# A change to a kernel

A Trainium2 kernel in Tile for eight cores. Each change is traced through the code before it is run; then its result is given, and at the end why.

## The inputs

From the reference program:

~~~python
kernel_name = 'mk_adaln_d1_jaxref_r4_9a39cb'
~~~

The reference program's inputs, by name, type and shape, before any split over the cores:

~~~text
L0_attn_x: bfloat16 [2, 1024, 1024]
L0_attn_wq: bfloat16 [1024, 1024]
L0_attn_wk: bfloat16 [1024, 1024]
L0_attn_wv: bfloat16 [1024, 1024]
L0_attn_wo: bfloat16 [1024, 1024]
L0_ffn_W_base: bfloat16 [1024, 1024]
L0_ffn_b_base: bfloat16 [1024]
L0_ffn_W_gate: bfloat16 [8, 1024]
L0_ffn_W_thr: bfloat16 [1024]
L0_ffn_b_thr: bfloat16 [1]
L0_ffn_A_w: bfloat16 [8, 16, 1024]
L0_ffn_B_w: bfloat16 [8, 1024, 16]
L0_c: bfloat16 [2, 1024]
L0_wmod: bfloat16 [1024, 6144]
~~~

## The kernel

This version passes the check below.

~~~python
import ml_dtypes
import numpy as np
import concourse.bass as bass
from concourse import mybir
from concourse.libnrt import (
    PhysicalAddress,
    get_dma_mask_from_physical,
    logical_to_physical_core_id,
)
from concourse.kernels.custom_comms.mesh import (
    tile_mesh_allgather_device,
    tile_mesh_alltoall_device,
)
F32 = mybir.dt.float32
F16 = mybir.dt.float16
BF16 = mybir.dt.bfloat16
AF = mybir.ActivationFunctionType
OP = mybir.AluOpType
AX = mybir.AxisListType
GROUPS = [list(range(8))]
P = 128
NEG = -1.0e30
SCALE = 1.0 / float(np.sqrt(32.0))
def input_shard_spec():
    col4 = (None, ("core_a", "core_b"))
    return {
        "L0_attn_wq": col4,
        "L0_attn_wk": col4,
        "L0_attn_wv": col4,
        "L0_ffn_W_base": (("core_a", "core_b", "hbm"), None),
        "L0_ffn_B_w": (None, ("core_a", "core_b", "hbm"), None),
    }
def _tables():
    inv = 1.0 / 10000.0 ** (np.arange(0, 32, 2).astype(np.float32) / 32.0)
    f = np.outer(np.arange(1024), inv).astype(np.float32)
    j = np.arange(P) % 32
    cosT = np.cos(f)[:, j // 2].T
    sinT = np.sin(f)[:, j // 2].T * np.where(j % 2 == 0, -1.0, 1.0)[:, None]
    perm = np.zeros((P, P))
    perm[np.arange(P) ^ 1, np.arange(P)] = 1.0
    cs = np.concatenate([cosT, sinT], axis=1).astype(np.float16)
    ip = np.concatenate([np.eye(P), perm], axis=1).astype(np.float16)
    k = np.arange(P)
    causal = np.concatenate(
        [
            np.where(k[None, :] > k[:, None], NEG, 0.0),
            np.where(k[:, None] > k[None, :], NEG, 0.0),
        ],
        axis=1,
    ).astype(ml_dtypes.bfloat16)
    sel = np.zeros((2, 10), np.float32)
    for c in range(8):
        sel[c % 2, c] = 1.0
    sel[:, 8:10] = np.eye(2)
    return cs, ip, causal, sel
def kernel(tc, ins, outs):
    nc = tc.nc
    x = ins["L0_attn_x"]
    wq, wk, wv, wo = (ins["L0_attn_" + n] for n in ("wq", "wk", "wv", "wo"))
    wmod, cin = ins["L0_wmod"], ins["L0_c"]
    W_base, b_base = ins["L0_ffn_W_base"], ins["L0_ffn_b_base"]
    W_gate, W_thr, b_thr = ins["L0_ffn_W_gate"], ins["L0_ffn_W_thr"], ins["L0_ffn_b_thr"]
    A_w, B_w = ins["L0_ffn_A_w"], ins["L0_ffn_B_w"]
    out = outs[0]
    cs_np, ip_np, causal_np, sel_np = _tables()
    cs_d = nc.inline_tensor(cs_np, name="cs_tab")
    ip_d = nc.inline_tensor(ip_np, name="ip_tab")
    causal_d = nc.inline_tensor(causal_np, name="causal_tab")
    sel_d = nc.inline_tensor(sel_np, name="sel_tab")
    pid = nc.sync.partition_id()
    with (
        tc.tile_pool(name="const", bufs=1) as cp,
        tc.tile_pool(name="work", bufs=2) as wp,
        tc.tile_pool(name="ps", bufs=1, space=bass.MemoryType.PSUM) as pp,
    ):
        nc.scalar.preload_act_table_set("natural_log_exp_and_others")
        NB = {"S": 2, "T": 3, "O": 1, "pj": 2}
        def psum(shape, dt, name, tag):
            return pp.tile(shape, dt, name=name, tag=tag, bufs=NB[tag])
        csm = cp.tile([16, P], BF16, name="csm")
        nc.sync.dma_start(out=csm[:], in_=cin[:, :].rearrange("b (k p) -> (b k) p", p=P))
        ip = cp.tile([P, 256], F16, name="ip")
        nc.scalar.dma_start(out=ip[:], in_=ip_d[:, :])
        ident, perm = ip[:, 0:128], ip[:, 128:256]
        wmA = cp.tile([P, 8, 256], BF16, name="wmA")
        nc.sync.dma_start(
            out=wmA[:],
            in_=wmod[:, bass.ds(pid * 256, 256)].rearrange("(k p) n -> p k n", p=P),
        )
        xt_all = cp.tile([P, 8, 1024], BF16, name="xt_all", tag="xog")
        xt = []
        xa = x[:, :, :].flatten_outer_dims()
        arow = nc.sync.snap((pid * 1024) & 1024)
        for i in range(8):
            t = xt_all[:, i, :]
            nc.sync.dma_start(out=t, in_=xa[bass.ds(arow + i * P, P), :])
            xt.append(t)
        w3 = {}
        for n, w in (("k", wk), ("q", wq)):
            w3[n] = cp.tile([P, 8, 256], BF16, name="w" + n)
            nc.sync.dma_start(out=w3[n][:], in_=w[:, :].rearrange("(k p) n -> p k n", p=P))
        sel = cp.tile([2, 3], F32, name="sel")
        nc.sync.dma_start(out=sel[:, 0:1], in_=sel_d[:, bass.ds(pid, 1)])
        nc.sync.dma_start(out=sel[:, 1:3], in_=sel_d[:, 8:10])
        cs = cp.tile([P, 2048], F16, name="cs")
        nc.sync.dma_start(out=cs[:], in_=cs_d[:, :])
        w3["v"] = cp.tile([P, 8, 256], BF16, name="wv")
        nc.sync.dma_start(out=w3["v"][:], in_=wv[:, :].rearrange("(k p) n -> p k n", p=P))
        causal = cp.tile([P, 256], BF16, name="causal")
        nc.sync.dma_start(out=causal[:], in_=causal_d[:, :])
        wbp = cp.tile([P, 1024], BF16, name="wbp")
        nc.sync.dma_start(out=wbp[:], in_=W_base[:, :])
        bwp = cp.tile([P, 8, 16], BF16, name="bwp")
        nc.sync.dma_start(out=bwp[:], in_=B_w[:, :, :].rearrange("e o r -> o e r"))
        wmB = cp.tile([P, 8, 512], BF16, name="wmB", tag="wmg")
        nc.sync.dma_start(
            out=wmB[:],
            in_=wmod[:, bass.ds(pid * 512 + 2048, 512)].rearrange("(k p) n -> p k n", p=P),
        )
        awp = cp.tile([P, 1024], BF16, name="awp")
        nc.sync.dma_start(out=awp[:], in_=A_w[:, :, :].rearrange("e r d -> (e r) d"))
        gt9 = cp.tile([9, 1024], BF16, name="gt9")
        nc.sync.dma_start(out=gt9[0:8, :], in_=W_gate[:, :])
        nc.sync.dma_start(out=gt9[8:9, :], in_=W_thr[:].unsqueeze(0))
        bthr = cp.tile([P, 1], BF16, name="bthr")
        nc.sync.dma_start(out=bthr[:], in_=b_thr[:].unsqueeze(0).broadcast_to([P, 1]))
        bb = cp.tile([1, 1024], BF16, name="bb")
        nc.sync.dma_start(out=bb[:], in_=b_base[:].unsqueeze(0))
        xres = []
        for t in range(2):
            r = cp.tile([P, 1024], BF16, name=f"xres{t}")
            for b in range(2):
                nc.sync.dma_start(
                    out=r[b * 64 : (b + 1) * 64, :],
                    in_=x[b, bass.ds(pid * 64 + t * 512, 64), :],
                )
            xres.append(r)
        identb = cp.tile([P, P], BF16, name="identb")
        nc.vector.tensor_copy(identb[:], ident)
        ones1 = cp.tile([1, P], BF16, name="ones1")
        nc.vector.memset(ones1[:], 1.0)
        eps = cp.tile([P, 1], F32, name="eps")
        nc.vector.memset(eps[:], 1e-5)
        QZ = [[[cp.tile([P, 512], F16, name=f"qz{h}{e}{s}") for s in range(2)] for e in range(2)] for h in range(2)]
        KZ = [[[cp.tile([P, 512], F16, name=f"kz{h}{g}{s}") for s in range(2)] for g in range(4)] for h in range(2)]
        MROW = [32, 0, 96, 64]
        for s in range(2):
            for h in range(2):
                for g in range(4):
                    nc.vector.memset(KZ[h][g][s][:], 0.0)
                    row = KZ[h][g][s][MROW[g] : MROW[g] + 1, :]
                    nc.scalar.activation(row, row, AF.Copy, bias=1.0)
        V = [cp.tile([P, 8, 33], F16, name=f"V{k}") for k in range(8)]
        for k in range(8):
            nc.gpsimd.memset(V[k][:, :, 32:33], 1.0)
        mx = [cp.tile([P, 4, P], F16, name=f"mx{i}") for i in range(2)]
        for i in range(2):
            nc.vector.memset(mx[i][:], 0.0)
        c32 = cp.tile([16, P], F32, name="c32")
        nc.scalar.activation(c32[:], csm[:], AF.Exp, scale=-1.0)
        nc.vector.tensor_scalar(c32[:], c32[:], 1.0, None, OP.add)
        nc.vector.reciprocal(c32[:], c32[:])
        c16s = cp.tile([16, P], F16, name="c16s")
        nc.vector.tensor_tensor(c16s[:], c32[:], csm[:], OP.mult)
        psc = psum([P, 16], F16, "psc", "pj")
        nc.tensor.transpose(psc[:], c16s[:], ident[:16, :16])
        cT = cp.tile([P, 2, 8], F16, name="cT")
        nc.vector.tensor_copy(cT[:], psc[:].rearrange("p (b k) -> p b k", b=2))
        psA = psum([2, 256], F32, "psA", "pj")
        for k in range(8):
            nc.tensor.matmul(psA[:], lhsT=cT[:, :, k], rhs=wmA[:, k, :], start=k == 0, stop=k == 7)
        rowA = cp.tile([2, 256], F32, name="rowA")
        nc.vector.tensor_copy(rowA[:], psA[:])
        allA = cp.tile([2, 8, 256], F32, name="allA", tag="allm")
        tile_mesh_allgather_device(tc, allA[:], rowA[:], "R p f -> S p R f", replica_groups=GROUPS)
        allA_f = allA[:].rearrange("p r f -> p (r f)")
        def ln_stats(src, n, tag):
            mv = wp.tile([P, n, 2], F32, name="mv" + tag, tag="mv" + tag)
            for i in range(n):
                st = wp.tile([P, 2, 6], F32, name="st", tag="st", bufs=4)
                for h in range(2):
                    nc.vector.bn_stats(st[:, h, :], src[i][:, h * 512 : (h + 1) * 512])
                nc.vector.bn_aggr(mv[:, i, :], st[:].rearrange("p a b -> p (a b)"))
            rs = wp.tile([P, n], F32, name="rs" + tag, tag="rs" + tag)
            nc.scalar.activation(rs[:], mv[:, :, 1], AF.Ln, bias=eps[:])
            nc.scalar.activation(rs[:], rs[:], AF.Exp, scale=-0.5)
            return mv, rs
        xh_all = cp.tile([P, 8, 1024], F16, name="xh_all", tag="xhwo")
        hT = [[cp.tile([P, 512], F16, name=f"hT{k}_{s}") for s in range(2)] for k in range(8)]
        def ln1(half):
            mv, rs = ln_stats(xt[half * 4 : half * 4 + 4], 4, "a")
            for i in range(4):
                nc.vector.tensor_scalar(
                    xh_all[:, half * 4 + i, :], xt[half * 4 + i], mv[:, i, 0:1], rs[:, i : i + 1],
                    OP.subtract, OP.mult,
                )
        def ln1_T(half, tags):
            res = []
            for kk in range(4):
                pst = psum([P, 2, 512], F16, "pst", tags[kk])
                for j in range(2):
                    for i in range(4):
                        nc.tensor.transpose(
                            pst[:, j, i * P : (i + 1) * P],
                            xh_all[:, half * 4 + i, (kk * 2 + j) * P : (kk * 2 + j + 1) * P], ident,
                        )
                res.append(pst)
            return res
        def ln1_evac(half, ps):
            for k in range(8):
                src, dst = ps[k // 2][:, k % 2, :], hT[k][half][:]
                if (k // 2) % 2 == 0:
                    nc.scalar.activation(
                        dst, src, AF.Identity, bias=modA[:, k : k + 1], scale=modA[:, 8 + k : 9 + k]
                    )
                else:
                    nc.vector.tensor_scalar(
                        dst, src, modA[:, 8 + k : 9 + k], modA[:, k : k + 1], OP.mult, OP.add
                    )
        ln1(0)
        ln1(1)
        t0 = ln1_T(0, ["S", "S", "T", "T"])
        psmA = psum([P, 16], F32, "psmA", "O")
        for i in range(16):
            nc.tensor.matmul(
                psmA[:, i : i + 1], lhsT=allA_f[:, i * P : (i + 1) * P], rhs=sel[:, 0:1],
                start=True, stop=True,
            )
        modA = cp.tile([P, 16], F32, name="modA")
        nc.vector.tensor_copy(modA[:, 0:8], psmA[:, 0:8])
        nc.vector.tensor_scalar(modA[:, 8:16], psmA[:, 8:16], 1.0, None, OP.add)
        ln1_evac(0, t0)
        t1 = ln1_T(1, ["T", "pj", "pj", "S"])
        ln1_evac(1, t1)
        wo_t = cp.tile([P, 8, 1024], BF16, name="wo_t", tag="xhwo")
        nc.sync.dma_start(out=wo_t[:], in_=wo[:, :].rearrange("(k p) n -> p k n", p=P))
        def qkv_half(s, hgs, tags, do_v):
            tl = slice(s * 512, (s + 1) * 512)
            tsin = slice(1024 + s * 512, 1536 + s * 512)
            nt = [0]
            def tag():
                nt[0] += 1
                return tags[nt[0] % len(tags)]
            for hg in hgs:
                r16s = {}
                for n in ("k", "q"):
                    ps = psum([P, 512], F32, "psq", tag())
                    for k in range(8):
                        nc.tensor.matmul(
                            ps[:], lhsT=w3[n][:, k, hg * P : (hg + 1) * P], rhs=hT[k][s][:],
                            start=k == 0, stop=k == 7,
                        )
                        if k % 4 == 3:
                            yield
                    r16 = wp.tile([P, 512], F16, name="r16", tag="r16", bufs=3)
                    nc.scalar.copy(r16[:], ps[:])
                    r16s[n] = r16
                for n in ("k", "q"):
                    r16 = r16s[n]
                    ps2 = psum([P, 512], F32, "psr", tag())
                    nc.tensor.matmul(ps2[:], lhsT=perm, rhs=r16[:], start=True, stop=True)
                    t1 = wp.tile([P, 512], F16, name="t1", tag="t1", bufs=2)
                    nc.gpsimd.tensor_tensor(t1[:], r16[:], cs[:, tl], OP.mult)
                    t2 = wp.tile([P, 512], F16, name="t2", tag="t2", bufs=2)
                    nc.vector.tensor_tensor(t2[:], ps2[:], cs[:, tsin], OP.mult)
                    if n == "q":
                        for e in range(2):
                            nc.vector.tensor_tensor(QZ[hg][e][s][:], t1[:], t2[:], OP.add)
                        for g in range(4):
                            nc.gpsimd.memset(QZ[hg][g % 2][s][MROW[g] : MROW[g] + 1, :], 0.0)
                    else:
                        for g in range(4):
                            rs_ = slice(32 * g, 32 * g + 32)
                            nc.vector.tensor_tensor(KZ[hg][g][s][rs_, :], t1[rs_, :], t2[rs_, :], OP.add)
                    yield
            if do_v:
                for i in range(4):
                    kt = s * 4 + i
                    ps = psum([P, 256], F32, "psv", tag())
                    for k in range(8):
                        nc.tensor.matmul(
                            ps[:], lhsT=hT[k][s][:, i * P : (i + 1) * P], rhs=w3["v"][:, k, :],
                            start=k == 0, stop=k == 7,
                        )
                    nc.scalar.copy(V[kt][:, :, 0:32], ps[:].rearrange("p (h d) -> p h d", h=8))
                    yield
        units = [(qb, hg, e) for qb in range(2) for hg in range(2) for e in range(2)]
        otok = [cp.tile([P, 4, 256], F16, name=f"otok{t}") for t in range(2)]
        osend = [cp.tile([P, 8, 2, 64], F16, name=f"osend{t}") for t in range(2)]
        def max_tiles(u):
            qb, hg, e = units[u]
            npart = qb + 1
            pm = wp.tile([P, 4, 2, 2], F32, name="pm", tag="pm", bufs=2)
            m = mx[u % 2]
            c0 = MROW[e]
            for qi in range(4):
                for part in range(npart):
                    diag = part == npart - 1
                    n = (qi + 1) * P if diag else 512
                    for i in range(2):
                        g = e + 2 * i
                        pss = psum([P, 512], F32, "pss", "S")
                        nc.tensor.matmul(
                            pss[:, :n], lhsT=QZ[hg][e][qb][:, qi * P : (qi + 1) * P],
                            rhs=KZ[hg][g][part][:, :n], start=True, stop=not diag,
                        )
                        if diag:
                            nc.tensor.matmul(
                                pss[:, n - P : n], lhsT=identb[:], rhs=causal[:, 0:P], start=False, stop=True
                            )
                        nc.vector.tensor_reduce(
                            pm[:, qi, i, part : part + 1] if npart > 1 else m[:, qi, MROW[g] : MROW[g] + 1],
                            pss[:, :n], AX.X, OP.max, negate=True,
                        )
                        yield
            if npart > 1:
                nc.vector.tensor_tensor(
                    m[:, :, c0 : c0 + 65 : 64], pm[:, :, :, 0], pm[:, :, :, 1], OP.min
                )
        def max_rows(u):
            qb, hg, e = units[u]
            other = 2 - 2 * e
            psm = psum([P, 512], F16, "psm", "S")
            for qi in range(4):
                nc.tensor.transpose(psm[:, qi * P : (qi + 1) * P], mx[u % 2][:, qi, :], ident)
            for i in range(2):
                r = MROW[e + 2 * i]
                nc.scalar.copy(QZ[hg][e][qb][r : r + 1, :], psm[r : r + 1, :])
        def exp_tiles(u):
            qb, hg, e = units[u]
            nk = qb * 4 + 4
            psO = psum([P, 4, 2, 33], F32, "psO", "O")
            pend = []
            def av(kt, pt):
                d = max(kt - qb * 4, 0)
                for qi in range(d, 4):
                    for i in range(2):
                        nc.tensor.matmul(
                            psO[:, qi, i, :], lhsT=pt[:, i, qi * P : (qi + 1) * P],
                            rhs=V[kt][:, hg * 4 + e + 2 * i, :],
                            start=kt == 0 and qi == 0 and i == 0,
                            stop=kt == nk - 1 and qi == 3 and i == 1,
                        )
            for kt in range(nk):
                d = kt - qb * 4
                lo = max(d, 0) * P
                pt = wp.tile([P, 2, 512], F16, name="pt", tag="pt", bufs=4)
                for i in range(2):
                    g = e + 2 * i
                    pT = psum([P, 512], F32, "pT", "T")
                    nc.tensor.matmul(
                        pT[:, lo:], lhsT=KZ[hg][g][kt // 4][:, (kt % 4) * P : (kt % 4 + 1) * P],
                        rhs=QZ[hg][e][qb][:, lo:], start=True, stop=d < 0,
                    )
                    if d >= 0:
                        nc.tensor.matmul(
                            pT[:, lo : lo + P], lhsT=identb[:], rhs=causal[:, P : 2 * P], start=False, stop=True
                        )
                    nc.scalar.activation(pt[:, i, lo:], pT[:, lo:], AF.Exp, scale=SCALE)
                    yield
                pend.append((kt, pt))
                if len(pend) > 1:
                    av(*pend.pop(0))
            av(*pend.pop(0))
            rec = wp.tile([P, 4, 2], F32, name="rec", tag="rec", bufs=2)
            nc.vector.reciprocal(rec[:], psO[:, :, :, 32])
            oo = otok[qb][:].rearrange("p q (h i c) -> p q h i c", h=4, i=2)[:, :, hg * 2 : hg * 2 + 2, e, :]
            nc.vector.tensor_tensor(
                oo, psO[:, :, :, 0:32], rec[:].unsqueeze(3).broadcast_to([P, 4, 2, 32]), OP.mult
            )
            if e == 1:
                psx = psum([P, 512], F16, "psx", "S")
                for qi in range(4):
                    nc.tensor.transpose(
                        psx[:, qi * P : (qi + 1) * P], otok[qb][:, qi, hg * P : (hg + 1) * P], ident
                    )
                nc.scalar.copy(
                    osend[qb][:, :, hg, :], psx[:].rearrange("p (s f) -> p s f", s=8)
                )
        wsh = cp.tile([P, 1152], BF16, name="wsh")
        AT = cp.tile([P, 8, 137], BF16, name="AT")
        wall = cp.tile([P, 8, 1152], BF16, name="wall")
        rowB = cp.tile([2, 1024], F32, name="rowB")
        gB = nc.dram_tensor("gB_scratch", [2, 8, 1024], F32)
        gbc = cp.tile([P, 2, 1024], F32, name="gbc", tag="wmg")
        allB = cp.tile([2, 4, 512], F32, name="allB", tag="allm")
        modB = cp.tile([P, 16, 2], F32, name="modB")
        def prep_share():
            for q4 in range(2):
                psw = psum([P, 512], BF16, "psw", "pj")
                for i in range(4):
                    k = q4 * 4 + i
                    nc.tensor.transpose(psw[:, i * P : (i + 1) * P], wbp[:, k * P : (k + 1) * P], identb[:])
                nc.scalar.copy(wsh[:, q4 * 512 : (q4 + 1) * 512], psw[:])
                yield
            psw = psum([P, P], BF16, "psw2", "pj")
            nc.tensor.transpose(psw[:], bwp[:].rearrange("p e r -> p (e r)"), identb[:])
            nc.scalar.copy(wsh[:, 1024:1152], psw[:])
            psB = psum([2, 512], F32, "psB", "pj")
            for k in range(8):
                nc.tensor.matmul(psB[:], lhsT=cT[:, :, k], rhs=wmB[:, k, :], start=k == 0, stop=k == 7)
            yield
            sgn = wp.tile([2, 512], F32, name="sgn", tag="sgn", bufs=1)
            nc.vector.tensor_copy(rowB[:, 0:512], psB[:])
            nc.vector.tensor_scalar(sgn[:], rowB[:, 0:512], 0.0, 2.0, OP.is_ge, OP.mult)
            nc.scalar.activation(rowB[:, 512:1024], rowB[:, 0:512], AF.Abs)
            nc.vector.tensor_scalar(rowB[:, 512:1024], rowB[:, 512:1024], 0.25, None, OP.max)
            nc.vector.scalar_tensor_tensor(
                rowB[:, 512:1024], sgn[:], -1.0, rowB[:, 512:1024], OP.add, OP.mult
            )
            tile_mesh_allgather_device(tc, gB[:, :, :], rowB[:], "R p f -> S p R f", replica_groups=GROUPS)
            nc.sync.dma_start(out=allB[:], in_=gB[:, 2:6, 0:512])
            for b in range(2):
                for j, r0 in ((0, 0), (1, 6)):
                    nc.sync.dma_start(
                        out=gbc[b * 64 : (b + 1) * 64, j, :].rearrange("p (r f) -> p r f", r=2),
                        in_=gB[b, r0 : r0 + 2, 512:1024].unsqueeze(0).broadcast_to([64, 2, 512]),
                    )
            tile_mesh_allgather_device(tc, wall[:], wsh[:], "R p f -> S p R f", replica_groups=GROUPS)
            yield
        def prep_local():
            for q4 in range(2):
                psw = psum([P, 512], BF16, "psw3", "pj")
                for i in range(4):
                    k = q4 * 4 + i
                    nc.tensor.transpose(psw[:, i * P : (i + 1) * P], awp[:, k * P : (k + 1) * P], identb[:])
                nc.scalar.copy(
                    AT[:, q4 * 4 : q4 * 4 + 4, 0:128], psw[:].rearrange("p (k n) -> p k n", k=4)
                )
                yield
            psw = psum([P, 8, 10], BF16, "psw4", "pj")
            for k in range(8):
                nc.tensor.transpose(psw[:, k, 0:9], gt9[:, k * P : (k + 1) * P], identb[:9, :9])
            nc.scalar.copy(AT[:, :, 128:137], psw[:, :, 0:9])
            yield
        def mod_cols():
            psmB = psum([P, 16, 2], F32, "psmB", "pj")
            for i in range(16):
                col = i * P
                nc.tensor.matmul(
                    psmB[:, i, :], lhsT=allB[:, col // 512, col % 512 : col % 512 + P], rhs=sel[:, 1:3],
                    start=True, stop=True,
                )
            nc.vector.tensor_copy(modB[:, 0:8, :], psmB[:, 0:8, :])
            nc.vector.tensor_scalar(modB[:, 8:16, :], psmB[:, 8:16, :], 1.0, None, OP.add)
            yield
        bthrn = cp.tile([P, 1], F32, name="bthrn")
        def exchange(t):
            orecv = cp.tile([P, 8, 2, 64], F16, name=f"orecv{t}")
            tile_mesh_alltoall_device(
                tc, orecv[:].rearrange("p r h f -> p r (h f)"),
                osend[t][:].rearrange("p s h f -> p s (h f)"), replica_groups=GROUPS,
            )
            return orecv
        def post(t, orecv):
            oc = wp.tile([P, 2, 8, 64], F16, name="oc", tag="oc", bufs=1)
            nc.vector.tensor_copy(oc[:].rearrange("p h r f -> p r h f"), orecv[:])
            x1 = wp.tile([P, 1024], F32, name="x1", tag="x1", bufs=1)
            add = nc.vector if t else nc.gpsimd
            st = wp.tile([P, 2, 6], F32, name="st2", tag="st2", bufs=2)
            for n in range(2):
                ps = psum([P, 512], F32, "psy", "pj")
                for r in range(4):
                    for hg in range(2):
                        nc.tensor.matmul(
                            ps[:], lhsT=oc[:, hg, 2 * r : 2 * r + 2, :].rearrange("p r f -> p (r f)"),
                            rhs=wo_t[:, r * 2 + hg, n * 512 : (n + 1) * 512],
                            start=r == 0 and hg == 0, stop=r == 3 and hg == 1,
                        )
                    if r == 1:
                        yield
                sl = slice(n * 512, (n + 1) * 512)
                nc.vector.tensor_tensor(x1[:, sl], ps[:], gbc[:, 0, sl], OP.mult)
                add.tensor_tensor(x1[:, sl], x1[:, sl], xres[t][:, sl], OP.add)
                nc.vector.bn_stats(st[:, n, :], x1[:, sl])
                yield
            mv = wp.tile([P, 2], F32, name="mv2", tag="mv2")
            nc.vector.bn_aggr(mv[:], st[:].rearrange("p a b -> p (a b)"))
            rs = wp.tile([P, 1], F32, name="rs2", tag="rs2")
            nc.scalar.activation(rs[:], mv[:, 1:2], AF.Ln, bias=eps[:])
            nc.scalar.activation(rs[:], rs[:], AF.Exp, scale=-0.5)
            xh = wp.tile([P, 1024], F16, name="xh2", tag="xh2", bufs=1)
            for n in range(2):
                sl = slice(n * 512, (n + 1) * 512)
                nc.vector.tensor_scalar(xh[:, sl], x1[:, sl], mv[:, 0:1], rs[:], OP.subtract, OP.mult)
            yield
            h2 = wp.tile([P, 8, P], F16, name="h2", tag="h2", bufs=1)
            for q4 in range(2):
                ps = psum([P, 4, P], F16, "psh", "pj")
                for i in range(4):
                    k = q4 * 4 + i
                    nc.tensor.transpose(ps[:, i, :], xh[:, k * P : (k + 1) * P], ident)
                for i in range(4):
                    k = q4 * 4 + i
                    for b in range(2):
                        src, dst = ps[:, i, b * 64 : b * 64 + 64], h2[:, k, b * 64 : b * 64 + 64]
                        if q4 or t == 0:
                            nc.scalar.activation(
                                dst, src, AF.Identity, bias=modB[:, k, b : b + 1],
                                scale=modB[:, 8 + k, b : b + 1],
                            )
                        else:
                            nc.vector.tensor_scalar(
                                dst, src, modB[:, 8 + k, b : b + 1], modB[:, k, b : b + 1],
                                OP.mult, OP.add,
                            )
                yield
            psa = psum([P, 137], F32, "psa", "S" if t == 0 else "T")
            for k in range(8):
                nc.tensor.matmul(psa[:], lhsT=h2[:, k, :], rhs=AT[:, k, :], start=k == 0, stop=k == 7)
            psf = []
            for n in range(2):
                sl = slice(n * 512, (n + 1) * 512)
                ps = psum([P, 4, P], F32, "psf", "pj" if t == 0 or n == 0 else "S")
                nc.tensor.matmul(ps[:], lhsT=ones1[:], rhs=bb[:, sl], start=True, stop=False)
                for k in range(8):
                    nc.tensor.matmul(
                        ps[:], lhsT=h2[:, k, :],
                        rhs=wall[:, n * 4 : n * 4 + 4, k * P : (k + 1) * P], start=False, stop=False,
                    )
                    if k == 3:
                        yield
                psf.append(ps)
                yield
            g1 = wp.tile([P, 8], F32, name="g1", tag="g1")
            m1 = wp.tile([P, 4], F32, name="m1", tag="m1")
            nc.vector.tensor_reduce(m1[:, 0:1], psa[:, 128:136], AX.X, OP.max, negate=True)
            nc.scalar.activation(g1[:], psa[:, 128:136], AF.Exp, bias=m1[:, 0:1])
            nc.scalar.activation(m1[:, 1:2], psa[:, 136:137], AF.Exp, bias=bthrn[:], scale=-1.0)
            nc.vector.reduce_sum(m1[:, 2:3], g1[:], AX.X)
            nc.vector.reciprocal(m1[:, 2:3], m1[:, 2:3])
            nc.vector.tensor_scalar(m1[:, 1:2], m1[:, 1:2], 1.0, None, OP.add)
            nc.vector.reciprocal(m1[:, 1:2], m1[:, 1:2])
            nc.vector.tensor_scalar(m1[:, 1:2], m1[:, 1:2], 0.125, None, OP.mult)
            nc.vector.tensor_scalar(g1[:], g1[:], m1[:, 2:3], m1[:, 1:2], OP.mult, OP.subtract)
            nc.vector.tensor_scalar(g1[:], g1[:], 0.0, None, OP.max)
            nc.vector.reduce_sum(m1[:, 3:4], g1[:], AX.X)
            nc.vector.tensor_scalar(m1[:, 2:3], m1[:, 3:4], 0.0, None, OP.is_equal)
            nc.vector.tensor_tensor(m1[:, 3:4], m1[:, 3:4], m1[:, 2:3], OP.add)
            nc.vector.reciprocal(m1[:, 3:4], m1[:, 3:4])
            nc.vector.tensor_scalar(g1[:], g1[:], m1[:, 3:4], 2.0, OP.mult, OP.mult)
            yield
            hw = wp.tile([P, 8, 16], F16, name="hw", tag="hw")
            nc.vector.tensor_tensor(
                hw[:], psa[:, 0:128].rearrange("p (e r) -> p e r", e=8),
                g1[:].unsqueeze(2).broadcast_to([P, 8, 16]), OP.mult,
            )
            pst = psum([P, P], F16, "psht", "S" if t == 0 else "T")
            nc.tensor.transpose(pst[:], hw[:].rearrange("p e r -> p (e r)"), ident)
            hwT = wp.tile([P, P], F16, name="hwT", tag="hwT")
            nc.scalar.copy(hwT[:], pst[:])
            yield
            o16 = wp.tile([P, 1024], BF16, name="o16", tag="o16", bufs=2)
            with tc.collective(replica_groups=GROUPS, shared_outs=[ogat[:]], sems=2, alternate_barrier_sems=True) as cc:
                for n in range(2):
                    sl = slice(n * 512, (n + 1) * 512)
                    ps = psf[n]
                    nc.tensor.matmul(
                        ps[:], lhsT=hwT[:], rhs=wall[:, n * 4 : n * 4 + 4, 1024:1152], start=False, stop=True
                    )
                    fo = wp.tile([P, 512], F32, name="fo", tag="fo", bufs=2)
                    nc.vector.tensor_tensor(fo[:], ps[:].rearrange("p a b -> p (a b)"), gbc[:, 1, sl], OP.mult)
                    add.tensor_tensor(o16[:, sl], fo[:], x1[:, sl], OP.add)
                    for arm in tc.SwitchCoreId([mybir.EngineType.Pool], n=128):
                        rank = arm.logical % 8
                        home = logical_to_physical_core_id(arm.logical - rank, arm.node_id_4)
                        to = PhysicalAddress.from_phys(home, node_id=arm.node_id_4)
                        cc.remote_dma(
                            ogat[:, rank, sl], o16[:, sl], remote_sem=cc.sems[n],
                            pid=to.pnc, routing_id=to.rid,
                            dma_engine_mask=get_dma_mask_from_physical(int(arm) % 128, home),
                        )
                        if rank == 0:
                            total = 0
                            for r in range(8):
                                src = logical_to_physical_core_id(arm.logical + r, arm.node_id_4)
                                total += bin(get_dma_mask_from_physical(src, home)).count("1")
                            cc.wait_inc(cc.sems[n], total, acquire=[ogat[:, :, sl]])
                    for b in range(2):
                        nc.sync.dma_start(
                            out=out[b, t * 512 : (t + 1) * 512, sl].rearrange("(r p) n -> p r n", p=64),
                            in_=ogat[b * 64 : (b + 1) * 64, :, sl],
                        )
        def run(g):
            for _ in g:
                pass
        def merge(*lists):
            items = []
            for li, l in enumerate(lists):
                for i, f in enumerate(l):
                    items.append(((i + 0.5) / len(l), li, i, f))
            for it in sorted(items, key=lambda z: z[:3]):
                it[3]()
        def steps(g, n):
            return [lambda: next(g, None)] * n
        def chain(*gs):
            for g in gs:
                yield from g
        ogat = cp.tile([P, 8, 1024], BF16, name="ogat", tag="xog")
        LEAD = 3
        ntile = [8 * (u[0] + 1) for u in units]
        A = [max_tiles(u) for u in range(8)]
        B = [exp_tiles(u) for u in range(8)]
        run(qkv_half(0, [0, 1], ["S", "T", "T", "S", "T"], True))
        nc.vector.tensor_scalar(bthrn[:], bthr[:], -1.0, None, OP.mult)
        side = chain(qkv_half(1, [0, 1], ["pj"], True), prep_share())
        nside = 2 * (4 + 2) + 4 + 4
        merge(steps(A[0], ntile[0]) , steps(side, 2))
        run(A[0])
        merge(steps(A[1], LEAD), steps(side, 2))
        max_rows(0)
        nc.gpsimd.memset(ogat[:].rearrange("p r f -> p (r f)").bitcast(F32), 0.0)
        orecv = {}
        p0 = None
        for u in range(8):
            a = []
            if u + 1 < 8:
                a += steps(A[u + 1], ntile[u + 1] - LEAD + 1)
            if u + 2 < 8:
                a += steps(A[u + 2], LEAD)
            s = []
            if u < 2:
                s = steps(side, (nside - 4) // 2 + 1)
            elif u == 3:
                run(side)
                s = steps(prep_local(), 4)
            elif u == 4:
                s = steps(mod_cols(), 2)
            elif u == 5:
                p0 = post(0, orecv[0])
                s = steps(p0, 10)
            elif u == 6:
                s = steps(p0, 12)
            merge(steps(B[u], ntile[u] + 1), a, s)
            run(B[u])
            if u == 6:
                run(p0)
            if u == 3:
                orecv[0] = exchange(0)
            if u + 1 < 8:
                max_rows(u + 1)
        run(post(1, exchange(1)))
~~~

## The check

Each version is built for the chip and then run in the instruction-level simulator with its race detector on. The run must end, and the outputs must be finite and agree with the reference within bounds. A version can fail by a data race, a semaphore race, a deadlock, NaN or inf, wrong values, a read of memory that it has not written, or a refusal by the build. The simulator fills memory that was never written with NaN and refuses most reads of bytes that still belong to an earlier tile. Tile gives a tile its slot at its first write; tiles of one tag take their slots in the order in which the code first writes them, while other ready work may be reordered; a deadlock over slots is found when the kernel is built.

## Change 1, to the kernel above

~~~diff
--- before.py
+++ after.py
@@ -48,10 +48,11 @@
         ],
         axis=1,
     ).astype(ml_dtypes.bfloat16)
-    sel = np.zeros((2, 10), np.float32)
+    sel = np.zeros((P, 8, 3), np.float32)
     for c in range(8):
-        sel[c % 2, c] = 1.0
-    sel[:, 8:10] = np.eye(2)
+        sel[:, c, c % 2] = 1.0
+        sel[:, c, 2] = c // 4
+    sel = sel.reshape(P, 24)
     return cs, ip, causal, sel
 def kernel(tc, ins, outs):
     nc = tc.nc
@@ -79,6 +80,8 @@
             return pp.tile(shape, dt, name=name, tag=tag, bufs=NB[tag])
         csm = cp.tile([16, P], BF16, name="csm")
         nc.sync.dma_start(out=csm[:], in_=cin[:, :].rearrange("b (k p) -> (b k) p", p=P))
+        sel = cp.tile([P, 3], F32, name="sel")
+        nc.scalar.dma_start(out=sel[:], in_=sel_d[:, bass.ds(nc.scalar.snap(nc.scalar.partition_id() * 3), 3)])
         ip = cp.tile([P, 256], F16, name="ip")
         nc.scalar.dma_start(out=ip[:], in_=ip_d[:, :])
         ident, perm = ip[:, 0:128], ip[:, 128:256]
@@ -95,13 +98,44 @@
             t = xt_all[:, i, :]
             nc.sync.dma_start(out=t, in_=xa[bass.ds(arow + i * P, P), :])
             xt.append(t)
+        identb = cp.tile([P, P], BF16, name="identb")
+        nc.vector.tensor_copy(identb[:], ident)
+        ones1 = cp.tile([1, P], BF16, name="ones1")
+        nc.vector.memset(ones1[:], 1.0)
+        eps = cp.tile([P, 1], F32, name="eps")
+        nc.vector.memset(eps[:], 1e-5)
+        c32 = cp.tile([16, P], F32, name="c32")
+        nc.scalar.activation(c32[:], csm[:], AF.Exp, scale=-1.0)
+        nc.vector.tensor_scalar(c32[:], c32[:], 1.0, None, OP.add)
+        nc.vector.reciprocal(c32[:], c32[:])
+        c16s = cp.tile([16, P], F16, name="c16s")
+        nc.vector.tensor_tensor(c16s[:], c32[:], csm[:], OP.mult)
+        psc = psum([P, 16], F16, "psc", "pj")
+        nc.tensor.transpose(psc[:], c16s[:], ident[:16, :16])
+        cT = cp.tile([P, 2, 8], F16, name="cT")
+        nc.vector.tensor_copy(cT[:], psc[:].rearrange("p (b k) -> p b k", b=2))
+        def mod_cols(w, ps):
+            for blk in range(2):
+                for k in range(8):
+                    nc.tensor.matmul(
+                        ps[:, blk, :], lhsT=w[:, k, blk * P : (blk + 1) * P], rhs=cT[:, :, k],
+                        start=blk == 0 and k == 0, stop=blk == 1 and k == 7,
+                    )
+        psA = psum([P, 2, 2], F32, "psA", "pj")
+        mod_cols(wmA, psA)
+        colA = cp.tile([P, 2, 2], F32, name="colA")
+        nc.vector.tensor_scalar(colA[:], psA[:], sel[:, 2:3], None, OP.add)
+        allA = cp.tile([P, 16, 2], F32, name="allA")
+        tile_mesh_allgather_device(
+            tc, allA[:].rearrange("p (r k) b -> p r (k b)", r=8), colA[:].rearrange("p k b -> p (k b)"),
+            "R p f -> S p R f", replica_groups=GROUPS,
+        )
         w3 = {}
         for n, w in (("k", wk), ("q", wq)):
             w3[n] = cp.tile([P, 8, 256], BF16, name="w" + n)
+            if n == "k":
+                nc.vector.tensor_copy(w3[n][0:1, 0, 0:1], colA[0:1, 0, 0:1])
             nc.sync.dma_start(out=w3[n][:], in_=w[:, :].rearrange("(k p) n -> p k n", p=P))
-        sel = cp.tile([2, 3], F32, name="sel")
-        nc.sync.dma_start(out=sel[:, 0:1], in_=sel_d[:, bass.ds(pid, 1)])
-        nc.sync.dma_start(out=sel[:, 1:3], in_=sel_d[:, 8:10])
         cs = cp.tile([P, 2048], F16, name="cs")
         nc.sync.dma_start(out=cs[:], in_=cs_d[:, :])
         w3["v"] = cp.tile([P, 8, 256], BF16, name="wv")
@@ -113,10 +147,11 @@
         bwp = cp.tile([P, 8, 16], BF16, name="bwp")
         nc.sync.dma_start(out=bwp[:], in_=B_w[:, :, :].rearrange("e o r -> o e r"))
         wmB = cp.tile([P, 8, 512], BF16, name="wmB", tag="wmg")
-        nc.sync.dma_start(
-            out=wmB[:],
-            in_=wmod[:, bass.ds(pid * 512 + 2048, 512)].rearrange("(k p) n -> p k n", p=P),
-        )
+        for c0, w_, src in ((0, 256, pid * 256 + 3072), (256, 128, pid * 128 + 2048), (384, 128, pid * 128 + 5120)):
+            nc.sync.dma_start(
+                out=wmB[:, :, c0 : c0 + w_],
+                in_=wmod[:, bass.ds(src, w_)].rearrange("(k p) n -> p k n", p=P),
+            )
         awp = cp.tile([P, 1024], BF16, name="awp")
         nc.sync.dma_start(out=awp[:], in_=A_w[:, :, :].rearrange("e r d -> (e r) d"))
         gt9 = cp.tile([9, 1024], BF16, name="gt9")
@@ -135,12 +170,6 @@
                     in_=x[b, bass.ds(pid * 64 + t * 512, 64), :],
                 )
             xres.append(r)
-        identb = cp.tile([P, P], BF16, name="identb")
-        nc.vector.tensor_copy(identb[:], ident)
-        ones1 = cp.tile([1, P], BF16, name="ones1")
-        nc.vector.memset(ones1[:], 1.0)
-        eps = cp.tile([P, 1], F32, name="eps")
-        nc.vector.memset(eps[:], 1e-5)
         QZ = [[[cp.tile([P, 512], F16, name=f"qz{h}{e}{s}") for s in range(2)] for e in range(2)] for h in range(2)]
         KZ = [[[cp.tile([P, 512], F16, name=f"kz{h}{g}{s}") for s in range(2)] for g in range(4)] for h in range(2)]
         MROW = [32, 0, 96, 64]
@@ -156,24 +185,6 @@
         mx = [cp.tile([P, 4, P], F16, name=f"mx{i}") for i in range(2)]
         for i in range(2):
             nc.vector.memset(mx[i][:], 0.0)
-        c32 = cp.tile([16, P], F32, name="c32")
-        nc.scalar.activation(c32[:], csm[:], AF.Exp, scale=-1.0)
-        nc.vector.tensor_scalar(c32[:], c32[:], 1.0, None, OP.add)
-        nc.vector.reciprocal(c32[:], c32[:])
-        c16s = cp.tile([16, P], F16, name="c16s")
-        nc.vector.tensor_tensor(c16s[:], c32[:], csm[:], OP.mult)
-        psc = psum([P, 16], F16, "psc", "pj")
-        nc.tensor.transpose(psc[:], c16s[:], ident[:16, :16])
-        cT = cp.tile([P, 2, 8], F16, name="cT")
-        nc.vector.tensor_copy(cT[:], psc[:].rearrange("p (b k) -> p b k", b=2))
-        psA = psum([2, 256], F32, "psA", "pj")
-        for k in range(8):
-            nc.tensor.matmul(psA[:], lhsT=cT[:, :, k], rhs=wmA[:, k, :], start=k == 0, stop=k == 7)
-        rowA = cp.tile([2, 256], F32, name="rowA")
-        nc.vector.tensor_copy(rowA[:], psA[:])
-        allA = cp.tile([2, 8, 256], F32, name="allA", tag="allm")
-        tile_mesh_allgather_device(tc, allA[:], rowA[:], "R p f -> S p R f", replica_groups=GROUPS)
-        allA_f = allA[:].rearrange("p r f -> p (r f)")
         def ln_stats(src, n, tag):
             mv = wp.tile([P, n, 2], F32, name="mv" + tag, tag="mv" + tag)
             for i in range(n):
@@ -220,15 +231,9 @@
         ln1(0)
         ln1(1)
         t0 = ln1_T(0, ["S", "S", "T", "T"])
-        psmA = psum([P, 16], F32, "psmA", "O")
-        for i in range(16):
-            nc.tensor.matmul(
-                psmA[:, i : i + 1], lhsT=allA_f[:, i * P : (i + 1) * P], rhs=sel[:, 0:1],
-                start=True, stop=True,
-            )
         modA = cp.tile([P, 16], F32, name="modA")
-        nc.vector.tensor_copy(modA[:, 0:8], psmA[:, 0:8])
-        nc.vector.tensor_scalar(modA[:, 8:16], psmA[:, 8:16], 1.0, None, OP.add)
+        nc.vector.tensor_scalar(modA[:], allA[:, :, 0], sel[:, 0:1], None, OP.mult)
+        nc.vector.scalar_tensor_tensor(modA[:], allA[:, :, 1], sel[:, 1:2], modA[:], OP.mult, OP.add)
         ln1_evac(0, t0)
         t1 = ln1_T(1, ["T", "pj", "pj", "S"])
         ln1_evac(1, t1)
@@ -377,14 +382,13 @@
                 nc.scalar.copy(
                     osend[qb][:, :, hg, :], psx[:].rearrange("p (s f) -> p s f", s=8)
                 )
-        wsh = cp.tile([P, 1152], BF16, name="wsh")
+        wsh = cp.tile([P, 1160], BF16, name="wsh")
         AT = cp.tile([P, 8, 137], BF16, name="AT")
-        wall = cp.tile([P, 8, 1152], BF16, name="wall")
-        rowB = cp.tile([2, 1024], F32, name="rowB")
-        gB = nc.dram_tensor("gB_scratch", [2, 8, 1024], F32)
+        wall = cp.tile([P, 8, 1160], BF16, name="wall")
+        rowB = cp.tile([2, 256], F32, name="rowB")
+        gB = nc.dram_tensor("gB_scratch", [2, 8, 256], F32)
         gbc = cp.tile([P, 2, 1024], F32, name="gbc", tag="wmg")
-        allB = cp.tile([2, 4, 512], F32, name="allB", tag="allm")
-        modB = cp.tile([P, 16, 2], F32, name="modB")
+        modB = wall[:].bitcast(F32)[:, :, 576:580].rearrange("p r (k b) -> p r k b", k=2)
         def prep_share():
             for q4 in range(2):
                 psw = psum([P, 512], BF16, "psw", "pj")
@@ -396,25 +400,28 @@
             psw = psum([P, P], BF16, "psw2", "pj")
             nc.tensor.transpose(psw[:], bwp[:].rearrange("p e r -> p (e r)"), identb[:])
             nc.scalar.copy(wsh[:, 1024:1152], psw[:])
-            psB = psum([2, 512], F32, "psB", "pj")
+            psC = psum([P, 2, 2], F32, "psC", "pj")
+            mod_cols(wmB, psC)
+            nc.vector.tensor_scalar(
+                wsh[:, 1152:1160].bitcast(F32), psC[:].rearrange("p k b -> p (k b)"), sel[:, 2:3], None, OP.add
+            )
+            yield
+            psB = psum([2, 256], F32, "psB", "pj")
             for k in range(8):
-                nc.tensor.matmul(psB[:], lhsT=cT[:, :, k], rhs=wmB[:, k, :], start=k == 0, stop=k == 7)
+                nc.tensor.matmul(psB[:], lhsT=cT[:, :, k], rhs=wmB[:, k, 256:512], start=k == 0, stop=k == 7)
             yield
-            sgn = wp.tile([2, 512], F32, name="sgn", tag="sgn", bufs=1)
-            nc.vector.tensor_copy(rowB[:, 0:512], psB[:])
-            nc.vector.tensor_scalar(sgn[:], rowB[:, 0:512], 0.0, 2.0, OP.is_ge, OP.mult)
-            nc.scalar.activation(rowB[:, 512:1024], rowB[:, 0:512], AF.Abs)
-            nc.vector.tensor_scalar(rowB[:, 512:1024], rowB[:, 512:1024], 0.25, None, OP.max)
-            nc.vector.scalar_tensor_tensor(
-                rowB[:, 512:1024], sgn[:], -1.0, rowB[:, 512:1024], OP.add, OP.mult
-            )
+            sgn = wp.tile([2, 256], F32, name="sgn", tag="sgn", bufs=1)
+            absv = wp.tile([2, 256], F32, name="absv", tag="absv", bufs=1)
+            nc.vector.tensor_scalar(sgn[:], psB[:], 0.0, 2.0, OP.is_ge, OP.mult)
+            nc.scalar.activation(absv[:], psB[:], AF.Abs)
+            nc.vector.tensor_scalar(absv[:], absv[:], 0.25, None, OP.max)
+            nc.vector.scalar_tensor_tensor(rowB[:], sgn[:], -1.0, absv[:], OP.add, OP.mult)
             tile_mesh_allgather_device(tc, gB[:, :, :], rowB[:], "R p f -> S p R f", replica_groups=GROUPS)
-            nc.sync.dma_start(out=allB[:], in_=gB[:, 2:6, 0:512])
             for b in range(2):
-                for j, r0 in ((0, 0), (1, 6)):
+                for j in range(2):
                     nc.sync.dma_start(
-                        out=gbc[b * 64 : (b + 1) * 64, j, :].rearrange("p (r f) -> p r f", r=2),
-                        in_=gB[b, r0 : r0 + 2, 512:1024].unsqueeze(0).broadcast_to([64, 2, 512]),
+                        out=gbc[b * 64 : (b + 1) * 64, j, :].rearrange("p (r f) -> p r f", r=8),
+                        in_=gB[b, :, j * 128 : (j + 1) * 128].unsqueeze(0).broadcast_to([64, 8, 128]),
                     )
             tile_mesh_allgather_device(tc, wall[:], wsh[:], "R p f -> S p R f", replica_groups=GROUPS)
             yield
@@ -432,17 +439,6 @@
             for k in range(8):
                 nc.tensor.transpose(psw[:, k, 0:9], gt9[:, k * P : (k + 1) * P], identb[:9, :9])
             nc.scalar.copy(AT[:, :, 128:137], psw[:, :, 0:9])
-            yield
-        def mod_cols():
-            psmB = psum([P, 16, 2], F32, "psmB", "pj")
-            for i in range(16):
-                col = i * P
-                nc.tensor.matmul(
-                    psmB[:, i, :], lhsT=allB[:, col // 512, col % 512 : col % 512 + P], rhs=sel[:, 1:3],
-                    start=True, stop=True,
-                )
-            nc.vector.tensor_copy(modB[:, 0:8, :], psmB[:, 0:8, :])
-            nc.vector.tensor_scalar(modB[:, 8:16, :], psmB[:, 8:16, :], 1.0, None, OP.add)
             yield
         bthrn = cp.tile([P, 1], F32, name="bthrn")
         def exchange(t):
@@ -496,12 +492,12 @@
                         src, dst = ps[:, i, b * 64 : b * 64 + 64], h2[:, k, b * 64 : b * 64 + 64]
                         if q4 or t == 0:
                             nc.scalar.activation(
-                                dst, src, AF.Identity, bias=modB[:, k, b : b + 1],
-                                scale=modB[:, 8 + k, b : b + 1],
+                                dst, src, AF.Identity, bias=modB[:, k // 2, k % 2, b : b + 1],
+                                scale=modB[:, 4 + k // 2, k % 2, b : b + 1],
                             )
                         else:
                             nc.vector.tensor_scalar(
-                                dst, src, modB[:, 8 + k, b : b + 1], modB[:, k, b : b + 1],
+                                dst, src, modB[:, 4 + k // 2, k % 2, b : b + 1], modB[:, k // 2, k % 2, b : b + 1],
                                 OP.mult, OP.add,
                             )
                 yield
@@ -604,7 +600,7 @@
         run(qkv_half(0, [0, 1], ["S", "T", "T", "S", "T"], True))
         nc.vector.tensor_scalar(bthrn[:], bthr[:], -1.0, None, OP.mult)
         side = chain(qkv_half(1, [0, 1], ["pj"], True), prep_share())
-        nside = 2 * (4 + 2) + 4 + 4
+        nside = 2 * (4 + 2) + 4 + 5
         merge(steps(A[0], ntile[0]) , steps(side, 2))
         run(A[0])
         merge(steps(A[1], LEAD), steps(side, 2))
@@ -624,8 +620,6 @@
             elif u == 3:
                 run(side)
                 s = steps(prep_local(), 4)
-            elif u == 4:
-                s = steps(mod_cols(), 2)
             elif u == 5:
                 p0 = post(0, orecv[0])
                 s = steps(p0, 10)
~~~

### Trace

1. The diff, hunk by hunk.
 - Tables: `sel` becomes [128, 24], three values per core.
 - `sel` load: now [P, 3], issued on the ACT queue at offset `partition_id() * 3`.
 - `identb`, `ones1`, `eps`, `c32`, `c16s`, `psc` and `cT` move up. `mod_cols(w, ps)` is new. `psA` is [P,2,2] in tag pj, followed by `colA`, then `allA` [P,16,2] without the tag `allm`.
 - A one-element copy into `w3["k"]` precedes its DMA.
 - `wmB` arrives by three DMAs.
 - `psmA` (tag O) goes, and `modA` comes from two vector operations.
 - `wsh` and `wall` grow to 1160 columns, `rowB` and `gB` shrink to 256, `allB` goes, and `modB` is an fp32 view of `wall`.
 - `prep_share` gains `psC` and one yield, `absv` is new, and the `gbc` loads are re-indexed.
 - The old `mod_cols` generator and its call at u == 4 go. `post` indexes a 4-D `modB`. `nside` gains one.

2. `sel`. Is the table right for each core? `sel[:, c, c % 2] = 1.0` gives columns 0 and 1 the batch choice. For core 5 the row is [0, 1, 1], at columns 15 to 17. The rows come from `arow = (pid * 1024) & 1024`, so core 5 holds batch 1, which agrees. The top offset is 7 * 3 + 3 = 24, the table's width. The offset register belongs to ACT and the DMA is issued on ACT, which the Trainium skill's DMA page lists as a hardware-descriptor queue. `sel` is written there before any operation that reads it is traced.

3. `mod_cols`. Does accumulation survive two blocks sharing one bank? The first matmul (blk 0, k 0) has start and writes columns 0-1. The next seven add to them. Then blk 1, k 0 has no start and writes columns 2-3, whose bits the first start cleared, so it overwrites; k 1 to 7 add. The Trainium skill's PSUM page names exactly this idiom: first_mm only on the first matmul in the bank, later groups on disjoint columns. There are 128 output partitions, so all four quadrants are cleared at the start. Operand shapes are lhsT [128,128] and rhs `cT[:, :, k]` [128,2], giving [128,2]. The bf16/fp16 operand pair only swaps roles.

4. `colA` and `allA`. `tensor_scalar(colA, psA, sel[:, 2:3], None, OP.add)` has one PSUM tensor and an SBUF pointer scalar, which is legal. Core c has modulation columns 256c to 256c+255. Scale starts at 1024, hence at c = 4, and `c // 4` adds the 1 there. In `allA`, index r*2+k holds columns (2r+k)*128 + p. Index 0 is shift chunk 0, 7 is core 3 block 1, 8 is scale chunk 0 from core 4, and 15 is the last scale chunk. The output view [128,8,4] matches the sent [128,4]. The helper's body is not printed. `allA` has its own slot, so no earlier tile's release is involved.

5. `modA`. The first operation is allA0*sel0; the second is allA1*sel1 + modA. With sel = [0,1], the result is batch 1. The 1 was already added on the senders, so dropping the old `OP.add` is right. All operands start at partition 0, so the quadrant hazard does not arise. The in-place operand has the same pattern, one element to one element.

6. The copy into `w3["k"]`. Can it close a cycle? The SP queue's wk DMA waits for DVE's copy, which needs `colA`, `psA`, `cT`, `psc`, then `csm` and `wmA` from SP and `ident` and `sel` from ACT. The two SP loads stand before wk on that queue, and the ACT loads need nothing from SP. There is no cycle. The DMA then overwrites the whole tile, so the stray element does not remain; the write-after-write is on the same tile, which Tile orders.

7. PSUM tags. pj has two slots: `psc`, then `psA`, then `ln1_T`'s second and third tiles of half 1. `psc` is released by the `cT` copy and `psA` by `colA`, and neither needs a later pj tile. Tag O loses its first user, and `psO` is the only one left. In `prep_share` the order is two `psw`, `psw2`, `psC`, `psB`; each is evacuated before the second tile after it needs the slot.

8. `wmB`. The sources are 256*pid+3072, covering shift and scale of the second norm; 128*pid+2048, the first gate; and 128*pid+5120, the second gate. For pid 7 the ends are 5120, 3072 and 6144, all inside the extent the old load reached. The three destinations, 0-255, 256-383 and 384-511, fill the tile. Its slot passes to `gbc` under tag `wmg`; the first `gbc` write follows `gB`, which follows `psB`. `mod_cols(wmB, psC)` is an earlier reader and counts as an accessor for the release.

9. Gates. `psB` is [2,256]. `sgn` is 2 or 0, and `(sgn - 1) * max(|x|, 0.25)` keeps the old formula. DVE and ACT both read `psB`; the two reads share a bank, and Tile serialises a same-bank pair within a tensor. `gbc[.., j, :]` takes `gB[b, :, j*128:(j+1)*128]`, so column r*128+f is core r's f. For r = 7 this covers 896 to 1023. Source and destination are both [64,8,128].

10. The fp32 values inside bf16 `wsh`. `wsh[:, 1152:1160].bitcast(F32)` starts at byte 2304, a multiple of 4, and holds four floats, matching `psC` as [128,4]. All 1160 columns are written before the gather: 0-1023 by two copies, 1024-1151 by `psw2`, 1152-1159 here. In `wall` a rank's row is 2320 bytes, i.e. 580 floats, and 576:580 is byte 2304 again. The matmuls read only columns 0-1151, so no engine takes those bits as bf16. Could a low half look like a bf16 NaN? Roughly one in 256 random halves has all exponent bits set, and 4096 are carried. Only the gather's DMA moves them, without a cast. The printed lines have no bf16 arithmetic on them, but a finiteness test inside the copy would be unseen. This remains a residual risk.

11. `modB` indexing. Shift chunk k is core k//2, block k%2; k = 7 gives core 3, block 1. Scale chunk k is core 4+k//2, and k = 7 gives core 7, block 1. Each use is a [128,1] fp32 pointer with b picking the batch; both scalars in the DVE form are fp32. The view is made before `wall` is written, but it is only a pattern; its first reader is in `post`, at u = 5, after the gather has been traced in `prep_share`.

12. Schedule counts. `qkv_half(1)` yields 2*6+4 = 16 and `prep_share` now yields 5, so 21 = `nside`. The steps run are 2+2, then (21-4)//2+1 = 9 twice, 22 in total; the gathers are traced by u = 1, and `run(side)` at u = 3 mops up. No call of the old `mod_cols` remains, and no printed line reads `allB`, `rowA` or `psmA`. Space shrinks: 8 KiB of `allm` goes, against 144 bytes of growth in `wsh` and `wall`.

13. Weighing. Shapes, indices, biases and tile lifetimes close. The riskiest new access is the fp32 `modB` view of `wall`, closed by `wsh[:, 1152:1160].bitcast(F32)` being written before `tile_mesh_allgather_device(tc, wall[:], wsh[:], ...)`. What stays open is a NaN-looking bit pattern in transit, and the unseen helper at four floats per row. The forecast is that the version should pass.

Verdict before the run: it passes the check (chance of passing: 77 in 100).

### Result

The version produced NaN or inf.

~~~text
concourse.bass_interp.WorkerFailure: Worker process crashed during simulation: 1 (exit code 1), 2 (exit code 1), 3 (exit code 1), 4 (exit code 1), 5 (exit code 1), 7 (exit code 1), 8 (exit code 1)
Worker 1 raised bass_rust.NonfiniteError: wsh_440 has 2 nan elements, 0.0013469827586206897%
(The other workers' errors are in this exception's `raised`, and on stderr.)
~~~

## Trying a fix

Step 10 found it: 2 NaN elements of `wsh_440` are 0.00134698% of 128 * 1160 = 148480 bf16 elements, so halves of the fp32 columns are being tested as bf16. The gather must move `wsh` and `wall` as fp32, where every element is finite.

~~~diff
--- before.py
+++ after.py
@@ -424,5 +424,7 @@
                         in_=gB[b, :, j * 128 : (j + 1) * 128].unsqueeze(0).broadcast_to([64, 8, 128]),
                     )
-            tile_mesh_allgather_device(tc, wall[:], wsh[:], "R p f -> S p R f", replica_groups=GROUPS)
+            tile_mesh_allgather_device(
+                tc, wall[:].bitcast(F32), wsh[:].bitcast(F32), "R p f -> S p R f", replica_groups=GROUPS,
+            )
             yield
         def prep_local():
~~~

Seen as fp32, a pair of finite bf16 weights takes its exponent from the finite upper one, and the four modulation values are proper floats. Both rows become 580 floats over the same 2320 bytes; space and order stay. The risk is a helper or test that goes by the tile's declared dtype rather than the view's, or a value fault behind this one. The gathers of `rowA`'s successor `colA` already send fp32, which favours a pass. Chance of passing: 82 in 100.

The patched version passed the check.

The pass bears out that the fp32 tail read as bf16 was the trouble; the patched version was not run on a chip. The patch only quiets the check: `wsh` and `wall` keep the same bytes, order and layout, and the same 2320-byte rows travel. It takes back no part of the change. "must move" is too strong: a separate F32 gather for the four values would also avoid bf16 elements.

## Why change 1 failed

The simulator's finiteness check judges elements by the dtype of the access, not by the tile's declared dtype: in the patched version both tiles are still declared BF16, the same bits travel through an F32 view, and the check passes. A low half reads as NaN when bits 14 to 7 are all ones and bits 6 to 0 are not all zero, which is 254 of 65536 patterns. Before the change `wsh` and `wall` held only bf16 weights, and the modulation values travelled as fp32 through `rowB` and `gB`.

The bytes were sound floats throughout: the matmuls read only columns 0 to 1151, and `post` read the tail only through the F32 view. The gather's body is not printed; if it is a plain DMA copy, which casts nothing between two BF16 tiles, a chip would move those bits unchanged, and only the checker objects.

The trace in hindsight. Step 10 reached the place and set it aside. It put the rate at "Roughly one in 256" and the count at "4096 are carried", yet never multiplied: about 16 NaN patterns over eight cores, about 2 per core, so a hit on at least one core was nearly certain. It then called this "a residual risk", and step 13 repeated that as "a NaN-looking bit pattern in transit".

Step 10 did name a finiteness test inside the copy, but gave it little weight because the helper's lines were unseen. The check's own text fails a version for NaN, and the call in the failing version passes `wsh[:]` as BF16 although its last eight columns hold floats. With that count, NaN was the first failure to weigh, although the helper's lines are not printed.

The other counts hold when redone: 16 + 5 yields make 21 for `nside`, 22 steps run, 144 bytes are added to `wsh` and `wall`, and the `modB` indices are right. The trace named no second fault, and the patched version showed none.

To carry over. When a change packs fp32 bits into a bf16 tile through `bitcast`, multiply the number of low halves by 256/65536, the share of random halves that read as NaN or inf, and treat a later read of those columns as bf16, a plain copy included, as exposed to the simulator's finiteness check.
